# A change to a kernel

A Trainium2 kernel in raw Bass. Each change is traced through the code before it is run; then its result is given, and at the end why.

## The inputs

The reference program's inputs, by name, type and shape:

~~~text
L0_attn_x: float32 [8, 1024, 256]
L0_attn_W_dt: float32 [256, 256]
L0_attn_b_dt: float32 [256]
L0_attn_W_B: float32 [8, 256]
L0_attn_W_C: float32 [8, 256]
L0_attn_A_log: float32 [256, 8]
L0_attn_D_param: float32 [256]
L0_ffn_gate_w: float32 [15, 256]
L0_ffn_fc1_w: float32 [15, 512, 256]
L0_ffn_fc1_b: float32 [15, 512]
L0_ffn_geglu_mult: float32 [15, 256]
L0_ffn_fc2_w: float32 [15, 256, 256]
L0_ffn_fc2_b: float32 [15, 256]
L0_ffn_s_fc1_w: float32 [1024, 256]
L0_ffn_s_fc1_b: float32 [1024]
L0_ffn_s_geglu_mult: float32 [512]
L0_ffn_s_fc2_w: float32 [256, 512]
L0_ffn_s_fc2_b: float32 [256]
~~~

## The kernel

This version passes the check below. Parts that the changes do not touch are left out, as marked.

~~~python
from contextlib import ExitStack
import concourse.bass as bass
from concourse import mybir
F32 = mybir.dt.float32
I32 = mybir.dt.int32
U32 = mybir.dt.uint32
BF16 = mybir.dt.bfloat16
ALU = mybir.AluOpType
ACT = mybir.ActivationFunctionType
AX = mybir.AxisListType
ds = bass.ds
P = 128
# ... lines 13 to 20 left out
TOPK = 3
SLOTS = 4
# ... lines 23 to 25 left out
def model_kernel(nc, x, W_dt_t, b_dt, W_bc_t, A_log, D_param, gate_t, fc1_t, fc1_b, mult_t, fc2_t,
                 fc2_b, s_fc1_t, s_fc1_b, s_mult, s_fc2_t, s_fc2_b, out):
    NB, T, D = x.shape
    N = A_log.shape[1]
    E, F = mult_t.shape[1], mult_t.shape[0]
    FS = s_mult.shape[0]
    TOK = NB * T
    TILES = TOK // P
    KD = D // P
    XT = TOK * TOPK // P + E
# ... lines 36 to 41 left out
    GT = 4
    GROUPS = TILES // GT
    def group_rows(t, g):
        return t[ds(g * (GT * P), GT * P), :].rearrange("(i p) d -> p i d", p=P)
    x_rows = x.rearrange("b t d -> (b t) d")
    out_rows = out.rearrange("b t d -> (b t) d")
    x_skip = nc.dram_tensor("x_skip", (TOK, D), F32, kind="Internal").ap()
    x_mid = nc.dram_tensor("x_mid", (TOK, D), F32, kind="Internal").ap()
    x_norm = nc.dram_tensor("x_norm", (TOK, D), F32, kind="Internal").ap()
    row_choice = nc.dram_tensor("row_choice", (XT * P, 1), F32, kind="Internal").ap()
    choice_out = nc.dram_tensor("choice_out", (TOK * SLOTS + XT * P, D), F32, kind="Internal").ap()
    with ExitStack() as ctx:
        def sb(name, shape, dt=F32):
            return ctx.enter_context(nc.sbuf_tensor(name, shape, dt))
        phase_sems = []
        phase_no = [0]
        def sem(name):
            phase_sems.append(nc.alloc_semaphore(f"{name}_of{phase_no[0]}"))
            return phase_sems[-1]
        passed = ctx.enter_context(nc.semaphore("passed"))
        def settle(eng):
            eng.sem_inc(passed, 1)
        def wait(eng, signal, count):
            if not isinstance(count, int) or count > 0:
                eng.wait_ge(signal, count)
        def rounds(eng, n, body):
            body(0)
            with eng.Fori(1, n) as i:
                body(i)
        def steps(eng, n, body, unroll):
            rounds = n // unroll
            for c in range(unroll):
                body(0, c, c)
            with eng.Fori(1, rounds - 1) as it:
                for c in range(unroll):
                    body(it, c, it * unroll + c)
            for c in range(unroll):
                body(rounds - 1, c, (rounds - 1) * unroll + c)
        def pairwise(eng, n, body):
            for j in range(2):
                body(j, j)
            with eng.Fori(1, (n - 1) // 2) as it:
                for s in range(2):
                    body(it * 2 + s, s)
            for j in range((n - 1) // 2 * 2, n):
                body(j, j % 2)
        def end_phase():
            nc.clear_and_free_semaphores(list(phase_sems))
# ... lines 90 to 92 left out
        def sems(name, n=2):
            return [sem(f"{name}{i}") for i in range(n)]
        bank = ctx.enter_context(nc.psum_tensor("bank", [P, 8, 512], F32))
        arena_x = sb("arena_x", [P, KD * TOK])
        arena_dt = sb("arena_dt", [P, KD * TOK])
        xT = arena_x[:, :].rearrange("p (k t) -> p k t", k=KD)
        dtT = arena_dt[:, :].rearrange("p (k t) -> p k t", k=KD)
        w1 = arena_dt[:, 0:KD * E * 2 * F].rearrange("p (k e f) -> p k (e f)", k=KD, e=E)
        w2 = arena_x[:, 0:KD * E * D].rearrange("p (k e f) -> p k (e f)", k=KD, e=E)
        b1 = arena_x[:, KD * E * D:KD * E * D + E * 2 * F]
        ident = sb("ident", [P, P])
        ones = sb("ones", [P, P])
        minus_half = sb("minus_half", [P, 1])
        half = sb("half", [P, 8])
        expert_no = sb("expert_no", [P, E])
        out_of_bounds = sb("out_of_bounds", [P, 1], I32)
# ... lines 109 to 115 stand in the diff
            sw1, sb1, sw2, sb2 = weights
            xm = [sb(f"xm{s}", [P, GT, D]) for s in range(2)]
            xa = [sb(f"xa{s}", [P, GT, D]) for s in range(2)]
            xaT = [sb(f"xaT{s}", [P, KD, GN]) for s in range(2)]
            sgel = [sb(f"sgel{c}", [P, GN]) for c in range(2)]
            sglu = [sb(f"sglu{s}", [P, KS, GN]) for s in range(2)]
            (xa_turned, xaT_made, gate_done, x_done, gelu_made, glu_made, o_done, bias_in, acc_made) = [sem(name) for name in (
                "xa_turned", "xaT_made", "gate_done", "x_done", "gelu_made", "glu_made", "o_done", "bias_in",
                "acc_made")]
            xa_loaded, xm_loaded, stored = sems("xa_loaded"), sems("xm_loaded"), sems("sh_stored")
            sh.stored = stored
            def load_xa(sp, j, s):
                wait(sp, xa_turned, j - 1)
                sp.dma_start(xa[s][:], group_rows(x_norm, j + g0)).then_inc(xa_loaded[s], 16)
            def load_xm(sp, j, s):
                if not isinstance(j, int) or j > 1:
# ... lines 132 to 139 stand in the diff
                if not isinstance(j, int) or j > 1:
                    store(sp, j - 2, s)
                load_xm(sp, j, s)
            def move_last(sp):
                for j in (n - 2, n - 1):
                    store(sp, j, j % 2)
                for s in range(2):
                    sp.wait_ge(stored[s], 16 * len(range(s, n, 2)))
            def products(pe, weights_ready):
# ... lines 149 to 156 left out
                def fc1(j, s):
                    pe.wait_ge(xaT_made, j + 1)
                    for i in range(KS):
# ... lines 160 to 170 left out
                def fc2(j, s):
                    pe.wait_ge(glu_made, KS * (j + 1))
                    for p in range(2):
                        wait(pe, acc_made, 2 * (j - 1) + p + 1)
# ... lines 175 to 182 left out
                def body(j, s):
                    if not isinstance(j, int) or j + 1 < n:
                        turn(j + 1, 1 - s)
                    fc1(j, s)
                    if not isinstance(j, int) or j > 0:
                        fc2(j - 1, 1 - s)
                pairwise(pe, n, body)
                fc2(n - 1, (n - 1) % 2)
            def copy_xT(act, j, s):
                act.wait_ge(xa_turned, j + 1)
                wait(act, x_done, KS * (j - 1))
                act.activation(xaT[s][:], bank[:, 4:6, :], ACT.Copy).then_inc(xaT_made, 1)
            def gelus(act, j, s):
                for i in range(KS):
# ... lines 197 to 200 left out
                    act.activation(sgel[i % 2][:], bank[:, 2 * (i % 2), :], ACT.Gelu,
                                   bias=sb1[:, KS + i:KS + i + 1]).then_inc(gelu_made, 1)
            def glu_part(dve, j, s, i):
                c = j * KS + i
# ... lines 205 to 207 left out
                settle(dve)
                dve.scalar_tensor_tensor(sglu[s][:, i, :], bank[:, 2 * (i % 2) + 1, :], sb1[:, i:i + 1],
                                         sgel[i % 2][:], ALU.add, ALU.mult).then_inc(glu_made, 1)
            def glus(dve, j, s):
                for i in range(KS):
                    glu_part(dve, j, s, i)
            def add_out(dve, j, s):
                dve.wait_ge(xm_loaded[s], (j - s) * 8 + 16)
                dve.tensor_tensor(xm[s][:], xm[s][:], sb2[:].unsqueeze(1).to_broadcast([P, GT, D]), ALU.add)\
                   .then_inc(bias_in, 1)
                dve.wait_ge(bias_in, j + 1)
                for p in range(2):
                    dve.wait_ge(o_done, 2 * j + p + 1)
# ... lines 221 to 226 stand in the diff
        with ExitStack() as part:
            def sb(name, shape, dt=F32):
                return part.enter_context(nc.sbuf_tensor(name, shape, dt))
            a_neg = sb("a_neg", [P, KD, N])
            pick = sb("pick", [3 * Q, N, P], BF16)
            pick_c = sb("pick_c", [3 * Q, N], BF16)
            bc3 = sb("bc3", [3 * Q, TOK], BF16)
            c_tok = sb("c_tok", [P, TILES, N])
            iota_i = sb("iota_i", [P, E], I32)
            in_bounds = sb("in_bounds", [P, NORMS])
            weights_part = ExitStack()
            def sb(name, shape, dt=F32):
                return weights_part.enter_context(nc.sbuf_tensor(name, shape, dt))
# ... lines 240 to 247 left out
            def sb(name, shape, dt=F32):
                return load_part.enter_context(nc.sbuf_tensor(name, shape, dt))
# ... lines 250 to 260 left out
            c_loaded = sem("c_loaded")
            c_made = sem("c_made")
            c_a = sem("c_a")
            x_loaded, skip_stored = sems("x_loaded", 4), sems("skip_stored", 4)
            (projected, mag_made, e_made, l_made, pos_made, sp_made, top_made, rest_made, mid_made,
             parts_made, c_turned, c_kept) = [sem(n) for n in (
                 "projected", "mag_made", "e_made", "l_made", "pos_made", "sp_made", "top_made", "rest_made",
                 "mid_made", "parts_made", "c_turned", "c_kept")]
            tanh_made, dt_made, g_made = sem("tanh_made"), sem("dt_made"), sem("g_made")
            NG = 8
            GW = KD * TOK // NG
            (stats_made, aggregated, eps_added, rstd_made, xn_made, xn_turned, xT_written, dx_made,
             skip_made) = [sem(n) for n in (
                 "stats_made", "aggregated", "eps_added", "rstd_made", "xn_made", "xn_turned", "xT_written", "dx_made",
                 "skip_made")]
            with nc.Block() as block:
                @block.sync
                def _(sp):
                    sp.dma_start(wdt[:], W_dt_t.rearrange("(k p) e -> p k e", p=P)).then_inc(c_loaded, 16)
                    sp.wait_ge(c_made, 1)
# ... lines 281 to 288 left out
                    def load(g, c):
                        sp.dma_start(xin[c][:], group_rows(x_rows, g)).then_inc(x_loaded[c], 16)
                    for c in range(4):
                        load(c, c)
                    def step(it, c, g):
                        sp.wait_ge(skip_made, g + 1)
                        sp.dma_start(group_rows(x_skip, g), xin[c][:]).then_inc(skip_stored[c], 16)
                        sp.wait_ge(skip_stored[c], (g - c) * 4 + 16)
                        if not isinstance(g, int) or g + 4 < GROUPS:
                            load(g + 4, c)
                    steps(sp, GROUPS, step, 4)
                @block.gpsimd
                def _(pool):
                    pool.memset(wbc[:], 0.0).then_inc(c_made, 1)
                    pool.memset(ident[:], 0.0).then_inc(c_made, 1)
                    pool.memset(pick_f[:], 0.0).then_inc(c_made, 1)
                    pool.memset(ones[:], 1.0).then_inc(c_made, 1)
                    pool.memset(minus_half[:], -0.5).then_inc(c_made, 1)
                    pool.memset(half[:], 0.5).then_inc(c_made, 1)
                    pool.memset(tanh_bias[:], -DT_MID * SHARP / (DT_HALF + 1e-8)).then_inc(c_made, 1)
                    pool.memset(one_col[:], 1.0).then_inc(c_made, 1)
                    pool.iota(iota_i[:], pattern=[[1, E]], base=0, channel_multiplier=0).then_inc(c_made, 1)
                    pool.wait_ge(c_made, 9)
                    pool.affine_select(out=ident[:], in_=ident[:], compare_op=ALU.not_equal, fill=1.0,
                                       base=0, pattern=[[-1, P]], channel_multiplier=1).then_inc(c_made, 1)
                    for q in range(3):
                        pool.affine_select(out=pick_f[:], in_=pick_f[:], compare_op=ALU.not_equal, fill=1.0,
                                           base=-q * Q, pattern=[[-1, Q]], channel_multiplier=1).then_inc(c_made, 1)
                        pool.wait_ge(c_made, 11 + q)
                    pool.tensor_copy(expert_no[:], iota_i[:]).then_inc(c_made, 1)
                    pool.tensor_copy(pick[:], pick_f[:, 0:N].unsqueeze(2).to_broadcast([3 * Q, N, P]))\
                        .then_inc(c_made, 1)
                    pool.tensor_copy(pick_c[:], pick_f[:, N:2 * N]).then_inc(c_made, 1)
                    def rstds(g, s):
# ... lines 323 to 325 left out
                        pool.tensor_scalar(rstd[s][:], meanvar[s][:, :, 1], EPS, None, ALU.add).then_inc(eps_added, 1)
# ... lines 327 to 329 left out
                    def add_skip(g, c):
                        pool.wait_ge(dx_made, g + 1)
                        pool.tensor_tensor(xin[c][:], xin[c][:], dx[c % 2][:], ALU.add).then_inc(skip_made, 1)
                    def add_log(j, s):
# ... lines 334 to 337 left out
                        pool.tensor_tensor(dt_j, dt_j, mag[s][:], ALU.add).then_inc(sp_made, 1)
                    def step(it, c, g):
                        rstds(g, c % 2)
                        if not isinstance(g, int) or g > 0:
                            add_skip(g - 1, (c - 1) % 4)
                        if not isinstance(g, int) or g > 2:
                            add_log(g - 3, 1 - c % 2)
# ... lines 345 to 350 left out
                def _(dve):
# ... lines 352 to 406 left out
                    def step(it, c, g):
# ... lines 408 to 437 left out
                def _(pe):
                    pe.wait_ge(c_made, 16)
# ... lines 440 to 468 left out
                    def step(it, c, g):
                        s = c % 2
                        turn(g, s)
                        if not isinstance(g, int) or g > 3:
                            turn_c(g - 4)
                        if not isinstance(g, int) or g > 0:
                            project(g - 1, 1 - s)
# ... lines 476 to 480 left out
                def _(act):
# ... lines 482 to 489 left out
                    def copy_xT(g):
                        act.wait_ge(xn_turned, g + 1)
                        act.activation(xT[:, :, ds(g * CH, CH)], bank[:, 5:7, :], ACT.Copy).then_inc(xT_written, 1)
# ... lines 493 to 507 left out
                    def step(it, c, g):
                        copy_xT(g)
                        if not isinstance(g, int) or g > 1:
                            logs(g - 2, c % 2)
# ... lines 512 to 514 left out
                    act.wait_ge(sp_made, GROUPS)
# ... lines 516 to 526 left out
            def sb(name, shape, dt=F32):
                return fast_part.enter_context(nc.sbuf_tensor(name, shape, dt))
            TB = T // P
            PAIRS = TB // 2
# ... lines 531 to 537 left out
            tanh_made, decay_made, b_spread, b_copied, u_made = (
                sem("z_tanh"), sem("decay_made"), sem("b_spread"), sem("b_copied"), sem("u_made"))
            scanned, turned, y_added, sq_made, sq_summed = (
                sem("scanned"), sem("turned"), sem("y_added"), sem("sq_made"), sem("sq_summed"))
            norms_checked, bounds_clear, checked = sem("norms_checked"), sem("bounds_clear"), sem("checked")
            acc_loaded, acc_stored = sems("acc_loaded"), sems("acc_stored")
            UNITS = NB * N
            with nc.Block() as block:
                def units(eng, body):
                    def pair(it):
                        for bs in range(2):
                            for n in range(N):
                                body(it * 2 + bs, bs, n, it * (2 * N) + bs * N + n)
                    rounds(eng, NB // 2, pair)
                @block.scalar
                def _(act):
                    act.preload_act_table_set("exp_and_others")
                    def square(n, j):
# ... lines 556 to 558 left out
                        act.activation(sq[s][:], state[s][:, :, 0:T:SEG], ACT.Square).then_inc(sq_made, 1)
                    def body(b, bs, n, j):
                        s = n % 2
                        for hf in range(2):
                            act.wait_ge(b_spread, 2 * j + hf + 1)
                            wait(act, u_made, 2 * (j - 2) + hf + 1)
                            act.activation(b_all[s][hf][:], bank[:, hf, :], ACT.Copy).then_inc(b_copied, 1)
                        wait(act, scanned, j - 1)
                        settle(act)
                        for k in range(KD):
                            last = act.activation(decay[s][:, k, :],
                                                  dtT4[:, k, ds(b, 1), :].rearrange("p o t -> p (o t)"),
# ... lines 571 to 576 left out
                            square(n + N - 1, j - 1)
                    units(act, body)
                    square(N - 1, UNITS - 1)
                @block.gpsimd
                def _(pool):
                    def body(b, bs, n, j):
# ... lines 583 to 591 stand in the diff
                                gT[:, :, ds(b, 1), hf * TH:(hf + 1) * TH].rearrange("p k o t -> p k (o t)"),
                                b_all[s][hf][:].unsqueeze(1).to_broadcast([P, KD, TH]), ALU.mult).then_inc(u_made, 1)
                    units(pool, body)
                @block.tensor
                def _(pe):
                    def spread(b, n, j):
                        for hf in range(2):
                            wait(pe, b_copied, 2 * (j - 1) + hf + 1)
                            pe.matmul(bank[:, hf, :], pick[:, n, :],
                                      bc3v[:, ds(b, 1), hf * TH:(hf + 1) * TH].rearrange("r o t -> r (o t)"),
                                      start=True, stop=True).then_inc(b_spread, 1)
                    def turn(n, j):
                        s = n % 2
                        pe.wait_ge(scanned, j + 1)
                        for p in range(PAIRS):
                            wait(pe, y_added, PAIRS * (j - 1) + p + 1)
                            settle(pe)
# ... lines 609 to 613 left out
                            last.then_inc(turned, 1)
                    def add_squares(b, bs, n, j):
                        pe.wait_ge(sq_made, j + 1)
# ... lines 617 to 625 left out
                    def body(b, bs, n, j):
                        if not isinstance(j, int) or j + 2 < UNITS:
                            spread(b + (n + 2) // N, (n + 2) % N, j + 2)
                        turn(n, j)
                        if not isinstance(j, int) or j > 0:
                            if n == 0:
                                add_squares(b - 1, 1 - bs, N - 1, j - 1)
                            else:
                                add_squares(b, bs, n - 1, j - 1)
# ... lines 635 to 643 left out
                def _(dve):
# ... lines 645 to 652 left out
                    def add_y(b, bs, n, j):
# ... lines 654 to 656 left out
                        for p in range(PAIRS):
                            dve.wait_ge(turned, PAIRS * j + p + 1)
                            wait(dve, y_added, PAIRS * (j - 1) + p + 1)
# ... lines 660 to 689 left out
                def _(sp):
                    def rows_of(t, b):
                        return t[ds(b * T, T), :].rearrange("(i p) d -> p i d", p=P)
                    def load(b, bs, earlier):
                        if earlier:
                            sp.wait_ge(acc_stored[bs], (b - bs) * 8)
                        sp.dma_start(y_acc[bs][:], rows_of(x_skip, b)).then_inc(acc_loaded[bs], 16)
                    def store(b, bs):
                        sp.wait_ge(y_added, (b + 1) * (N * PAIRS))
                        sp.dma_start(rows_of(x_mid, b), y_acc[bs][:]).then_inc(acc_stored[bs], 16)
# ... lines 700 to 713 left out
            with nc.If(rescaled > 0):
                nc.all_engine_barrier()
                scan_part = ExitStack()
                def sb(name, shape, dt=F32):
                    return scan_part.enter_context(nc.sbuf_tensor(name, shape, dt))
# ... lines 719 to 730 left out
                z_made, tanh_z, dA_made, scanned = sems("z_made"), sems("tanh_z"), sems("dA_made"), sems("scanned")
                b_spread, c_spread, u_made, hc_made = sem("b_spread"), sem("c_spread"), sem("u_made"), sem("hc_made")
                decayed, h0_made, sq_made, sq_summed = sem("decayed"), sem("h0_made"), sem("sq_made"), sem("sq_summed")
                norm2_made, norm_made, eps_in, inv_made = sem("norm2_made"), sem("norm_made"), sem("eps_in"), sem("inv_made")
                scale_made, h0_in, dA_cut, y_made, last_kept = (sem("scale_made"), sem("h0_in"), sem("dA_cut"),
                                                                 sem("y_made"), sem("last_kept"))
# ... lines 737 to 745 left out
                with nc.Block() as block:
                    def segments(eng, body):
                        def pair(it):
                            for s in range(2):
                                body(it, s, it * 2 + s, SEG)
# ... lines 751 to 768 left out
                        def body(it, s, seg, L):
                            z = dA[s][:, 0:W * L]
                            act.wait_ge(z_made[s], it + 1)
                            act.activation(z, z, ACT.Tanh).then_inc(tanh_z[s], 1)
                            act.wait_ge(tanh_z[s], it + 1)
                            act.activation(z, z, ACT.Exp, scale=DA_HALF / SHARP).then_inc(dA_made[s], 1)
# ... lines 775 to 866 left out
                def sb(name, shape, dt=F32):
                    return turn_part.enter_context(nc.sbuf_tensor(name, shape, dt))
# ... lines 869 to 876 left out
                        def body(i):
                            wait(sp, x2_made, i)
                            sp.dma_start(xs[:], x_skip[ds(i * P, P), :]).then_inc(xs_loaded, 16)
                            sp.wait_ge(x2_made, i + 1)
                            sp.dma_start(x_mid[ds(i * P, P), :], x2[:]).then_inc(x2_stored, 16)
# ... lines 882 to 885 left out
                        def body(i):
                            wait(act, y_turned, i)
                            act.activation(ycp[:], xT[:, :, ds(i * P, P)], ACT.Copy).then_inc(y_copied, 1)
# ... lines 889 to 891 left out
                        def body(i):
                            pe.wait_ge(y_copied, i + 1)
                            wait(pe, x2_made, i)
                            for k in range(KD):
                                last = pe.transpose(bank[:, 0, k * P:(k + 1) * P], ycp[:, k, :], ident[:])
                            last.then_inc(y_turned, 1)
# ... lines 898 to 900 left out
                        def body(i):
                            dve.wait_ge(xs_loaded, 16 * (i + 1))
                            dve.wait_ge(y_turned, i + 1)
                            wait(dve, x2_stored, 16 * i)
                            dve.tensor_tensor(x2[:], xs[:], bank[:, 0, 0:D], ALU.add).then_inc(x2_made, 1)
# ... lines 906 to 908 left out
        with ExitStack() as part:
            def sb(name, shape, dt=F32):
                return part.enter_context(nc.sbuf_tensor(name, shape, dt))
            weight = sb("weight", [P, TILES, TOPK])
            row_i = sb("row_i", [P, TILES, TOPK], I32)
# ... lines 914 to 919 left out
            def sb(name, shape, dt=F32):
                return route_part.enter_context(nc.sbuf_tensor(name, shape, dt))
# ... lines 922 to 945 left out
            with nc.Block() as block:
                @block.sync
                def _(sp):
                    sp.dma_start(gate[:], gate_t.rearrange("(k p) e -> p k e", p=P)).then_inc(gate_loaded, 16)
                    def store(g, s):
                        sp.wait_ge(xn2_made, g + 1)
                        sp.dma_start(group_rows(x_norm, g), xn2[s][:]).then_inc(xn2_stored[s], 16)
                    def body(it, c, g):
                        wait(sp, xn2_made, g - 3)
                        sp.dma_start(x2[c][:], group_rows(x_mid, g)).then_inc(x2_loaded[c], 16)
                        if not isinstance(g, int) or g > 1:
                            store(g - 2, c % 2)
# ... lines 958 to 962 left out
                def _(pool):
# ... lines 964 to 970 left out
                    def pair(it):
# ... lines 972 to 990 left out
                def _(pe):
# ... lines 992 to 1001 left out
                    def pair(it):
# ... lines 1003 to 1017 left out
                def _(act):
                    act.preload_act_table_set("exp_and_others")
                    def pair(it):
                        for s in range(2):
                            g = it * 2 + s
                            act.wait_ge(xn2_turned, g + 1)
                            wait(act, logit_done, g - 1)
                            act.activation(xn2T[s][:], bank[:, 2 * s:2 * s + 2, :].rearrange("p b (i t) -> p (b i) t", t=D),
                                           ACT.Copy).then_inc(xn2T_made, 1)
# ... lines 1027 to 1031 left out
                def _(dve):
# ... lines 1033 to 1078 left out
                    def step(it, c, g):
                        s = c % 2
                        if not isinstance(g, int) or g + 1 < GROUPS:
                            measure(g + 1, (c + 1) % 4)
                        normalise(g, c)
                        if not isinstance(g, int) or g > 1:
                            copy_logits(g - 2, s)
                            three_best(g - 2, s)
# ... lines 1087 to 1096 left out
                    dve.wait_ge(kept, GROUPS)
# ... lines 1098 to 1117 left out
            def sb(name, shape, dt=F32):
                return rank_part.enter_context(nc.sbuf_tensor(name, shape, dt))
# ... lines 1120 to 1123 left out
            goes_on_made = sem("goes_on_made")
# ... lines 1125 to 1138 left out
            before = sb("before", [P, P])
            before_clear, before_made = sem("before_clear"), sem("before_made")
            r_pool, r_dve, r_pe, cleared = sem("r_pool"), sem("r_dve"), sem("r_pe"), sem("cleared")
            HT = TILES // 2
            with nc.Block() as block:
                @block.sync
                def _(sp):
                    sp.wait_ge(r_pool, 6)
                    sp.dma_start(row_choice.rearrange("(p j) o -> p (j o)", p=P), unused[:]).then_inc(cleared, 16)
                    sp.wait_ge(cleared, 16)
                @block.gpsimd
                def _(pool):
# ... lines 1151 to 1159 left out
                    pool.iota(unused_i[:], pattern=[[1, XT]], base=SLOTS * TOK, channel_multiplier=XT).then_inc(r_pool, 1)
# ... lines 1161 to 1174 left out
                def _(dve):
# ... lines 1176 to 1197 left out
                    for hf in range(2):
# ... lines 1199 to 1203 left out
                        chain(dve.tensor_tensor(r, r, bank[:, hf, 0:HT * E].rearrange("p (i e) -> p i e", e=E),
                                                ALU.add))
                    chain(dve.tensor_tensor(row_f[:], row_f[:], base[:].unsqueeze(1).to_broadcast([P, TILES, E]),
                                            ALU.add))
                    for k in range(TOPK):
                        chain(dve.tensor_tensor(one_row[:], row_f[:], chosen[:, :, k, :], ALU.mult))
                        chain(dve.tensor_reduce(picked[:, :, k], one_row[:], AX.X, ALU.add))
                    chain(dve.tensor_copy(row_i[:], picked[:]))
                    chain(dve.tensor_tensor(past[:], tile_no[:].unsqueeze(2).to_broadcast([1, XT, E]),
                                            tiles_to[0:1, :].unsqueeze(1).to_broadcast([1, XT, E]), ALU.is_ge))
                    chain(dve.tensor_reduce(exp_f[:], past[:], AX.X, ALU.add))
# ... lines 1215 to 1218 left out
            end_phase()
            def sb(name, shape, dt=F32):
                return part.enter_context(nc.sbuf_tensor(name, shape, dt))
            b2 = sb("b2", [P, E * D])
            shared_weights = (sb("sw1", [P, KD, 2 * FS]), sb("sb1", [P, 2 * KS]), sb("sw2", [P, KS, D]),
                              sb("sb2", [P, D]))
# ... lines 1225 to 1240 stand in the diff
            assert (G1 - 1) // 2 * 2 <= LOADS
            with nc.Block() as block:
                @block.sync
                def _(sp):
                    sh.load_xa(sp, 0, 0)
                    sp.dma_start(sw1[:], s_fc1_t.rearrange("(k p) f -> p k f", p=P)).then_inc(s_loaded, 16)
# ... lines 1247 to 1251 left out
                    def body(j, s):
                        sh.move(sp, j, s)
                    pairwise(sp, G1, body)
                    sh.move_last(sp)
                @block.gpsimd
                def _(pool):
                    pool.iota(choice_i[:], pattern=[[SLOTS * P, TILES], [1, TOPK]], base=0, channel_multiplier=SLOTS)\
                        .then_inc(c_made, 1)
# ... lines 1260 to 1280 stand in the diff
                        pe.wait_ge(s_loaded, 80)
                        pe.wait_ge(s_scaled, 1)
                    sh.products(pe, weights_ready)
                @block.scalar
                def _(act):
                    act.preload_act_table_set("gelu_and_others")
# ... lines 1287 to 1289 left out
                    def load_part(j):
                        at1, at2 = ds(j * W1P, W1P), ds(j * W2P, W2P)
# ... lines 1292 to 1295 left out
                    sh.copy_xT(act, 0, 0)
                    act.wait_ge(s_loaded, 80)
                    act.dma_start(wmul[:], mult_t.rearrange("(k p) e -> p k e", p=P)).then_inc(w_loaded, 16)
                    def body(j, s):
                        if not isinstance(j, int) or j + 1 < G1:
                            sh.copy_xT(act, j + 1, 1 - s)
                        if not isinstance(j, int) or j < LOADS:
                            load_part(j)
                        sh.gelus(act, j, s)
# ... lines 1305 to 1307 left out
                def _(dve):
# ... lines 1309 to 1311 left out
                    def body(j, s):
                        sh.glus(dve, j, s)
                        if not isinstance(j, int) or j > 0:
                            sh.add_out(dve, j - 1, 1 - s)
                    pairwise(dve, G1, body)
                    dve.wait_ge(w_loaded, (4 * LOADS + 1) * 16)
                    for k in range(KD):
                        rows_k = w2[:, k, :].rearrange("p (e d) -> p e d", e=E)
                        dve.tensor_tensor(rows_k, rows_k, wmul[:, k, :].unsqueeze(2).to_broadcast([P, E, D]),
                                          ALU.mult).then_inc(w_scaled, 1)
# ... lines 1322 to 1325 left out
            def sb(name, shape, dt=F32):
                return exp_part.enter_context(nc.sbuf_tensor(name, shape, dt))
# ... lines 1328 to 1341 left out
            ids_loaded, ids_turned, ids_made = sem("ids_loaded"), sem("ids_turned"), sem("ids_made")
            rt_made, slot_made = sem("rt_made"), sem("slot_made")
            xg_loaded, ye_stored = sems("xg_loaded", NB4), sems("ye_stored", NB4)
            (xg_turned, xgT_made, h_done, hid_made, gelu_made, glu_made, glu_turned, gluT_made, y_done,
             ye_made) = [sem(n) for n in ("xg_turned", "xgT_made", "h_done", "hid_made", "gelu_made", "glu_made",
                                          "glu_turned", "gluT_made", "ye_done", "ye_made")]
            with nc.Block() as block:
                @block.sync
                def _(sp):
                    sp.dma_start(row_ids[:], row_choice.rearrange("(q s p) o -> q s (p o)", s=2, p=P)).then_inc(ids_loaded, 16)
                    sp.wait_ge(ids_loaded, 16)
                @block.gpsimd
                def _(pool):
                    pool.wait_ge(ids_made, 3)
                    def gather(it, c, j):
                        wait(pool, xg_loaded[c], 16 * it)
                        pool.tensor_copy(rt[c][:], tokens[:, c % 2, ds(it * TR + c // 2, 1)]).then_inc(rt_made, 1)
# ... lines 1359 to 1361 left out
                        pool.indirect_dma_start(
                            out=xg[c][:], out_offset=None, in_=x_norm,
                            in_offset=bass.IndirectOffsetOnAxis(ap=rt[c][:, 0:1], axis=0)).then_inc(xg_loaded[c], 16)
                    def scatter(it, c, j):
                        wait(pool, ye_stored[c], 16 * it)
                        pool.tensor_copy(to_slot[c][:], ids[:, c % 2, ds(it * TR + c // 2, 1)]).then_inc(slot_made, 1)
# ... lines 1368 to 1370 left out
                        pool.indirect_dma_start(
                            out=choice_out, out_offset=bass.IndirectOffsetOnAxis(ap=to_slot[c][:, 0:1], axis=0),
                            in_=ye[c][:], in_offset=None).then_inc(ye_stored[c], 16)
# ... lines 1374 to 1376 left out
                    def step(it, c, j):
                        if not isinstance(j, int) or j + AHEAD < XT:
                            gather(it + (c + AHEAD) // NB4, (c + AHEAD) % NB4, j + AHEAD)
                        if not isinstance(j, int) or j > 0:
                            scatter(it if c else it - 1, (c - 1) % NB4, j - 1)
# ... lines 1382 to 1386 left out
                def _(pe):
# ... lines 1388 to 1427 left out
                    def step(it, c, j):
                        if not isinstance(j, int) or j + 2 < XT:
                            turn_x(c + 2, it + (c + 2) // NB4, j + 2)
                        if not isinstance(j, int) or j + 1 < XT:
                            fc1(c + 1, j + 1)
                        turn_glu(c, j)
                        if not isinstance(j, int) or j > 0:
                            fc2(c + 1, j - 1)
# ... lines 1436 to 1438 left out
                def _(act):
# ... lines 1440 to 1454 left out
                    def step(it, c, j):
# ... lines 1456 to 1466 left out
                def _(dve):
# ... lines 1468 to 1473 left out
                    def add_bias(c, j):
# ... lines 1475 to 1478 left out
                        dve.tensor_tensor(hid[s][:], bank[:, 2 + s, :], b1[:, ds(e_no * (2 * F), 2 * F)],
                                          ALU.add).then_inc(hid_made, 1)
                    def gate_glu(c, j):
# ... lines 1482 to 1485 left out
                        dve.tensor_tensor(glu[s][:], hid[s][:, 0:F], act_g[s][:], ALU.mult).then_inc(glu_made, 1)
                    def take_y(c, it, j):
                        e_no = dve.value_load(tile_expert[0:1, ds(j, 1)], min_val=0, max_val=E - 1)
                        dve.wait_ge(y_done, j + 1)
                        wait(dve, ye_stored[c % NB4], 16 * it)
                        dve.tensor_tensor(ye[c % NB4][:], bank[:, 6 + c % 2, 0:D], b2[:, ds(e_no * D, D)], ALU.add)\
# ... lines 1492 to 1494 left out
                    def step(it, c, j):
                        if not isinstance(j, int) or j + 1 < XT:
                            add_bias(c + 1, j + 1)
                        if not isinstance(j, int) or j > 0:
                            take_y(c + NB4 - 1, it if c else it - 1, j - 1)
                        if not isinstance(j, int) or j + 1 < XT:
                            gate_glu(c + 1, j + 1)
                    steps(dve, XT, step, NB4)
                    take_y(NB4 - 1, XT // NB4 - 1, XT - 1)
            exp_part.close()
            end_phase()
# ... lines 1506 to 1599 stand in the diff
    from concourse import mybir as _mybir
    from concourse.bass_utils import run_bass_kernel_spmd
    a = {k: np.asarray(v) for k, v in inputs.items()}
    laid = {
        "x": a["L0_attn_x"],
        "W_dt_t": a["L0_attn_W_dt"].T,
        "b_dt": a["L0_attn_b_dt"],
        "W_bc_t": np.concatenate([a["L0_attn_W_B"], a["L0_attn_W_C"]], axis=0).T,
# ... lines 1608 to 1632 left out
~~~

## The check

Each version is built for the chip and then run in the instruction-level simulator with its race detector on. The run must end, and the outputs must be finite and agree with the reference within bounds. A version can fail by a data race, a semaphore race, a deadlock, NaN or inf, wrong values, a read of memory that it has not written, or a refusal by the build. The simulator fills memory that was never written with NaN and refuses most reads of bytes that still belong to an earlier tile.

## Change 1, to the kernel above

~~~diff
--- before.py
+++ after.py
@@ -109,7 +109,7 @@
         KS = FS // P
         GN = GT * P
         G1 = 10
-        def shared_expert(phase_sb, weights, g0, n):
+        def shared_expert(phase_sb, weights, g0, n, to, summed_up=None):
             sh = Memory()
             def sb(name, shape):
                 return phase_sb(f"{name}_from{g0}", shape)
@@ -132,8 +132,11 @@
                     sp.wait_ge(stored[s], (j - s) * 8)
                 sp.dma_start(xm[s][:], group_rows(x_mid, j + g0)).then_inc(xm_loaded[s], 16)
             def store(sp, j, s):
-                sp.wait_ge(acc_made, 2 * (j + 1))
-                sp.dma_start(group_rows(x_mid, j + g0), xm[s][:]).then_inc(stored[s], 16)
+                if summed_up is None:
+                    sp.wait_ge(acc_made, 2 * (j + 1))
+                else:
+                    summed_up(sp, j)
+                sp.dma_start(group_rows(to, j + g0), xm[s][:]).then_inc(stored[s], 16)
             def move(sp, j, s):
                 if not isinstance(j, int) or j + 1 < n:
                     load_xa(sp, j + 1, 1 - s)
@@ -221,6 +224,7 @@
                     dve.tensor_tensor(xm[s][:, 2 * p:2 * p + 2, :], xm[s][:, 2 * p:2 * p + 2, :],
                                       bank[:, 6 + p, :].rearrange("p (i d) -> p i d", i=2), ALU.add)\
                        .then_inc(acc_made, 1)
+            sh.load_xm, sh.store, sh.xm = load_xm, store, xm
             (sh.load_xa, sh.move, sh.move_last, sh.products, sh.copy_xT, sh.gelus, sh.glu_part, sh.glus, sh.add_out) = (
                 load_xa, move, move_last, products, copy_xT, gelus, glu_part, glus, add_out)
             return sh
@@ -583,9 +587,8 @@
                         s = n % 2
                         for hf in range(2):
                             pool.wait_ge(b_copied, 2 * j + hf + 1)
-                            if hf == 0:
-                                wait(pool, turned, PAIRS * (j - 1))
-                                wait(pool, sq_made, j - 1)
+                            wait(pool, turned, PAIRS * (j - 2) + (hf + 1) * (PAIRS // 2))
+                            wait(pool, sq_made, j - 1)
                             settle(pool)
                             pool.tensor_tensor(
                                 state[s][:, :, hf * TH:(hf + 1) * TH],
@@ -1225,16 +1228,16 @@
             shared_part = ExitStack()
             def sb(name, shape, dt=F32):
                 return shared_part.enter_context(nc.sbuf_tensor(name, shape, dt))
-            sh = shared_expert(sb, shared_weights, 0, G1)
+            sh = shared_expert(sb, shared_weights, 0, G1, x_mid)
             sw1, sb1, sw2, sb2 = shared_weights
             smul = sb("smul", [P, KS])
             s_loaded, s_scaled = sem("s_loaded"), sem("s_scaled")
             wmul = sb("wmul", [P, KD, E])
-            to_row = [sb(f"to_row{s}", [P, TOPK], I32) for s in range(2)]
-            choice = [sb(f"choice{s}", [P, TOPK]) for s in range(2)]
+            to_row = [sb(f"to_row{c}", [P, TOPK], I32) for c in range(4)]
+            choice = [sb(f"choice{c}", [P, TOPK]) for c in range(4)]
             choice_i = sb("choice_i", [P, TILES, TOPK], I32)
             choice_all = sb("choice_all", [P, TILES, TOPK])
-            c_made, c_copied, c_sent = sem("c_made"), sems("c_copied"), sems("c_sent")
+            c_made, c_copied, c_sent = sem("c_made"), sem("c_copied"), sems("c_sent", 4)
             w_loaded, w_scaled = sem("w_loaded"), sem("w_scaled")
             LOADS = max(n for n in range(1, G1) if E * D % n == 0)
             W1P, W2P = E * 2 * F // LOADS, E * D // LOADS
@@ -1260,21 +1263,24 @@
                     pool.wait_ge(c_made, 1)
                     pool.tensor_copy(choice_all[:], choice_i[:]).then_inc(c_made, 1)
                     pool.wait_ge(c_made, 2)
-                    def pair(it):
-                        for s in range(2):
-                            wait(pool, c_sent[s], 48 * it)
-                            pool.tensor_copy(to_row[s][:], row_i[:, ds(it * 2 + s, 1), :].rearrange("p o k -> p (o k)"))
-                            pool.tensor_copy(choice[s][:], choice_all[:, ds(it * 2 + s, 1), :].rearrange("p o k -> p (o k)"))\
-                                .then_inc(c_copied[s], 1)
-                            pool.wait_ge(c_copied[s], it + 1)
-                            settle(pool)
-                            for k in range(TOPK):
-                                pool.indirect_dma_start(
-                                    out=row_choice, out_offset=bass.IndirectOffsetOnAxis(ap=to_row[s][:, k:k + 1], axis=0),
-                                    in_=choice[s][:, k:k + 1], in_offset=None).then_inc(c_sent[s], 16)
-                    rounds(pool, TILES // 2, pair)
-                    for s in range(2):
-                        pool.wait_ge(c_sent[s], 48 * (TILES // 2))
+                    def copy_rows(it, c, t):
+                        wait(pool, c_sent[c], 48 * it)
+                        pool.tensor_copy(to_row[c][:], row_i[:, ds(t, 1), :].rearrange("p o k -> p (o k)"))
+                        pool.tensor_copy(choice[c][:], choice_all[:, ds(t, 1), :].rearrange("p o k -> p (o k)"))\
+                            .then_inc(c_copied, 1)
+                    def step(it, c, t):
+                        if not isinstance(t, int) or t + 1 < TILES:
+                            copy_rows(it + (c + 1) // 4, (c + 1) % 4, t + 1)
+                        pool.wait_ge(c_copied, t + 1)
+                        settle(pool)
+                        for k in range(TOPK):
+                            pool.indirect_dma_start(
+                                out=row_choice, out_offset=bass.IndirectOffsetOnAxis(ap=to_row[c][:, k:k + 1], axis=0),
+                                in_=choice[c][:, k:k + 1], in_offset=None).then_inc(c_sent[c], 16)
+                    copy_rows(0, 0, 0)
+                    steps(pool, TILES, step, 4)
+                    for c in range(4):
+                        pool.wait_ge(c_sent[c], 48 * (TILES // 4))
                 @block.tensor
                 def _(pe):
                     def weights_ready():
@@ -1506,94 +1512,114 @@
             def sb(name, shape, dt=F32):
                 return part.enter_context(nc.sbuf_tensor(name, shape, dt))
             G2 = GROUPS - G1
+            assert G1 == 2 * (G2 - 1)
+            order = [0, 1, 2]
+            for j in range(2, G2 - 1):
+                order += [2 * j - 1, G1 + j - 2, 2 * j]
+            order += [G1 - 1, G1 + G2 - 3, G1 + G2 - 2, G1 + G2 - 1]
+            assert sorted(order) == list(range(GROUPS))
+            RING = 4
             Y3, TT = GT * TOPK * D, GT * D
-            y3 = [arena_x[:, s * Y3:(s + 1) * Y3].rearrange("p (i d) -> p i d", i=GT) for s in range(2)]
-            total = [arena_dt[:, s * TT:(s + 1) * TT].rearrange("p (i d) -> p i d", i=GT) for s in range(2)]
-            sh = shared_expert(sb, shared_weights, G1, G2)
-            y3_loaded, total_loaded, stored = sems("y3_loaded"), sems("total_loaded"), sems("stored")
+            y3 = [arena_x[:, c * Y3:(c + 1) * Y3].rearrange("p (i d) -> p i d", i=GT) for c in range(RING)]
+            total = [arena_dt[:, c * TT:(c + 1) * TT].rearrange("p (i d) -> p i d", i=GT) for c in range(RING)]
+            y3_loaded, total_loaded, stored = sems("y3_loaded", RING), sems("total_loaded", RING), sems("stored", RING)
             summed = [sem(f"summed{k}") for k in range(TOPK)]
+            def place(g):
+                return order.index(g)
+            def summed_up(eng, j):
+                eng.wait_ge(summed[TOPK - 1], GT * (place(G1 + j) + 1))
+            sh = shared_expert(sb, shared_weights, G1, G2, out_rows, summed_up)
             with nc.Block() as block:
                 @block.sync
                 def _(sp):
-                    def load(g, s):
-                        wait(sp, summed[TOPK - 1], GT * (g - 1))
+                    def load(q):
+                        g, c = order[q], q % RING
+                        wait(sp, summed[TOPK - 1], GT * (q - RING + 1))
                         for i in range(GT):
-                            choices = choice_out[ds((g * GT + i) * (P * SLOTS), P * SLOTS), :]
-                            sp.dma_start(y3[s][:, i, :],
+                            t = g * GT + i
+                            choices = choice_out[t * P * SLOTS:(t + 1) * P * SLOTS, :]
+                            sp.dma_start(y3[c][:, i, :],
                                          choices.rearrange("(p k) d -> p (k d)", k=SLOTS)[:, 0:TOPK * D])\
-                              .then_inc(y3_loaded[s], 16)
-                        if not isinstance(g, int) or g > 1:
-                            sp.wait_ge(stored[s], (g - s) * 8)
-                        if isinstance(g, int) and g >= G1:
-                            j = g - G1
-                            sp.wait_ge(sh.stored[j % 2], 16 * (j // 2 + 1))
-                        sp.dma_start(total[s], group_rows(x_mid, g)).then_inc(total_loaded[s], 16)
-                    def store(g, s):
-                        sp.wait_ge(summed[TOPK - 1], GT * (g + 1))
-                        sp.dma_start(group_rows(out_rows, g), total[s]).then_inc(stored[s], 16)
-                    load(0, 0)
-                    load(1, 1)
-                    with sp.Fori(1, G1 // 2) as it:
-                        for s in range(2):
-                            store(it * 2 + s - 2, s)
-                            load(it * 2 + s, s)
-                    for g in range(G1 // 2 * 2, GROUPS):
-                        store(g - 2, g % 2)
-                        load(g, g % 2)
-                    for s in range(2):
-                        store(GROUPS - 2 + s, s)
-                        sp.wait_ge(stored[s], 8 * GROUPS)
+                              .then_inc(y3_loaded[c], 16)
+                        if g < G1:
+                            wait(sp, stored[g % RING], 16 * (g // RING))
+                            sp.dma_start(total[g % RING], group_rows(x_mid, g)).then_inc(total_loaded[g % RING], 16)
+                    def store(g):
+                        sp.wait_ge(summed[TOPK - 1], GT * (place(g) + 1))
+                        sp.dma_start(group_rows(out_rows, g), total[g % RING]).then_inc(stored[g % RING], 16)
+                    for q in range(GROUPS):
+                        if q >= RING and order[q - RING] < G1:
+                            store(order[q - RING])
+                        load(q)
+                    for q in range(GROUPS - RING, GROUPS):
+                        if order[q] < G1:
+                            store(order[q])
+                    for c in range(RING):
+                        sp.wait_ge(stored[c], 16 * len(range(c, G1, RING)))
                 @block.gpsimd
                 def _(pool):
-                    sh.load_xa(pool, 0, 0)
-                    def body(j, s):
-                        sh.move(pool, j, s)
-                    pairwise(pool, G2, body)
+                    for j in range(2):
+                        sh.load_xm(pool, j, j)
+                    for j in range(2, G2):
+                        sh.store(pool, j - 2, j % 2)
+                        sh.load_xm(pool, j, j % 2)
                     sh.move_last(pool)
                 @block.tensor
                 def _(pe):
                     sh.products(pe, lambda: None)
                 @block.scalar
                 def _(act):
+                    sh.load_xa(act, 0, 0)
+                    sh.load_xa(act, 1, 1)
                     act.preload_act_table_set("gelu_and_others")
                     sh.copy_xT(act, 0, 0)
                     def body(j, s):
+                        if not isinstance(j, int) or j + 2 < G2:
+                            sh.load_xa(act, j + 2, s)
                         if not isinstance(j, int) or j + 1 < G2:
                             sh.copy_xT(act, j + 1, 1 - s)
                         sh.gelus(act, j, s)
                     pairwise(act, G2, body)
                 @block.vector
                 def _(dve):
-                    def add_choices(tiles):
-                        for t in tiles:
-                            if t % GT == 0:
-                                g, s = t // GT, t // GT % 2
-                                dve.wait_ge(total_loaded[s], (g - s) * 8 + 16)
-                                dve.wait_ge(y3_loaded[s], (g - s) * (8 * GT) + 16 * GT)
+                    def add_choices(places):
+                        for u in places:
+                            if u % GT == 0:
+                                q = u // GT
+                                g = order[q]
+                                dve.wait_ge(y3_loaded[q % RING], 16 * GT * (q // RING + 1))
+                                if g < G1:
+                                    dve.wait_ge(total_loaded[g % RING], 16 * (g // RING + 1))
                         for k in range(TOPK):
                             if k:
-                                dve.wait_ge(summed[k - 1], tiles[-1] + 1)
-                            for t in tiles:
-                                s, i = t // GT % 2, t % GT
+                                dve.wait_ge(summed[k - 1], places[-1] + 1)
+                            for u in places:
+                                q, i = u // GT, u % GT
+                                g = order[q]
+                                onto = total[g % RING] if g < G1 else sh.xm[(g - G1) % 2][:]
                                 dve.scalar_tensor_tensor(
-                                    total[s][:, i, :], y3[s][:, i, k * D:(k + 1) * D], weight[:, t, k:k + 1],
-                                    total[s][:, i, :], ALU.mult, ALU.add).then_inc(summed[k], 1)
-                    LATE = 2
-                    READY = TILES - 2 * GT
+                                    onto[:, i, :], y3[q % RING][:, i, k * D:(k + 1) * D],
+                                    weight[:, g * GT + i, k:k + 1], onto[:, i, :], ALU.mult, ALU.add)\
+                                   .then_inc(summed[k], 1)
+                    def upto(done, end):
+                        while done < end:
+                            n = min(2 if end - done <= 2 else GT, end - done)
+                            add_choices(range(done, done + n))
+                            done += n
+                        return done
                     done = 0
                     for j in range(G2):
+                        end = GT if j == 0 else 3 * GT if j == 1 else 3 * GT * j if j < G2 - 1 else TILES - 2 * GT
                         for i in range(KS):
                             sh.glu_part(dve, j, j % 2, i)
-                            if j > 1 and i == 0:
+                            if j > 0 and i < 2:
+                                done = upto(done, done + 2)
+                            if j > 1 and i == 2:
                                 sh.add_out(dve, j - 2, j % 2)
-                            upto = max(0, j * KS + i + 1 - LATE) * READY // (G2 * KS - LATE)
-                            if upto > done:
-                                add_choices(range(done, upto))
-                            done = upto
+                        done = upto(done, end)
                     for j in (G2 - 2, G2 - 1):
                         sh.add_out(dve, j, j % 2)
-                        add_choices(range(done, done + GT))
-                        done += GT
+                        done = upto(done, done + GT)
 def kernel(**inputs):
     import numpy as np
     import concourse.bacc as bacc
~~~

### Trace

1. The hunks in order.
 - `shared_expert` gains `to` and `summed_up`.
 - `store` waits either on `acc_made` or through `summed_up`, and writes `to`.
 - `sh` exports `load_xm`, `store` and `xm`.
 - The fast-scan pool wait on `turned` becomes one per half.
 - The first shared phase passes `x_mid`. The `to_row`/`choice` slots go from 2 to 4, with `c_sent` 4 and a single `c_copied`.
 - The row scatter is pipelined by one tile through `copy_rows` and `steps`.
 - The last phase gets `order`, `RING = 4`, four `y3` and four `total` slots. The late groups are summed in `sh.xm`, pool moves `xm`, ACT loads `xa`, and the DVE schedule is new.

2. Sizes. `bank[:, 6 + p, :]` split with i=2 gives D=256, so KD=2. `bank[:, hf, :]` holds TH=512 columns, so T=1024 and PAIRS=4. `assert G1 == 2 * (G2 - 1)` with G1=10 gives G2=6, GROUPS=16, TILES=64, TOK=8192. `arena_x` has 16384 floats per partition, and four `y3` slots take 4*3072=12288. Four `total` slots take 4096 of 16384. Both fit. `to_row` and `choice` grow by only a few bytes.

3. Scan wait. Does `wait(pool, turned, PAIRS * (j - 2) + (hf + 1) * (PAIRS // 2))` free the half that is overwritten? At j=2 the waits are 2 and 4: two pairs of unit 0 for half 0, four for half 1. At j=16 they are 58 and 60, matching unit 14. At j=0 and 1 the counts are at most 0 and are skipped. `sq_made` is still awaited at j-1. The lines showing each pair's columns are left out. On ascending pairs the halves match.

4. Scatter. Is a slot refilled early? `copy_rows(1, 0, 4)` runs in step t=3 and waits `c_sent[0] >= 48`, all three DMAs of tile 0. In the loop, c=3 fills slot 0 for it+1 and waits 48*(it+1). At t=63 the integer guard skips the copy. `wait_ge(c_copied, t + 1)` covers tile t even though t+1 was queued, since one engine increments it in order. The final waits are 48*16 per slot. This closes with full counts and no partial DMA sum.

5. Order list. `[0,1,2]`, then `[3,10,4]`, `[5,11,6]`, `[7,12,8]`, then `[9,13,14,15]`: sixteen distinct groups. Places of 10..15 are 4, 7, 10, 13, 14, 15, so `summed_up` waits 20, 32, 44, 56, 60, 64.

6. SP ring. At q=4 it stores group 0 after summed 4, then loads `y3[0]`. Group 4 at q=5 waits `stored[0] >= 16`, and store(0) was issued at q=4. Group 9 at q=12 waits `stored[1] >= 32`, from stores of 1 and 5, both issued by then. The last store is group 9. The final counts are 48, 48, 32, 32, which fit groups 0..9. No cycle here.

7. ACT loads. `load_xa` 0 and 1 have no positive wait. In body j, load j+2 waits `xa_turned >= j + 1`, which `copy_xT(j)` already met. `pairwise` with n=6 runs 0,1, then 2,3, then 4,5, and loads end at 5. Each slot's load follows the transposes that read it.

8. Pool moves. `store(0)` waits summed 20, then `load_xm(2)` waits `stored[0] >= 16`. On DVE, 20 is reached in j=2, before add_out(2) at j=4. Store 1 needs 32, reached in j=3, store 2 needs 44 in j=4, and store 3 needs 56 in j=5. Loads 4 and 5 follow. PE `fc2(j - 1)` needs add_out(j-2), which comes in DVE body j after glu parts fed by the earlier `fc1(j)`. No deadlock appears.

9. DVE schedule. j=0 ends at 4. j=1 takes 4-6, 6-8, 8-12. j=2 takes 12-14, 14-16, then `sh.add_out(dve, 0, 0)` at i=2, then 16-20 and 20-24. Places 16..19 are group 10, so `onto = sh.xm[0][:]`. The wanted program order holds: add_out(0) precedes them. Similarly add_out(1) precedes 28..31, add_out(2) precedes 40..43, and add_out(3) precedes 52..55.

10. Is the completion of add_out ordered with the new read of `xm`? Writer: `dve.tensor_tensor(xm[s][:, 2 * p:2 * p + 2, :], ...).then_inc(acc_made, 1)`. Reader at k=0: `scalar_tensor_tensor(onto[:, i, :], ..., onto[:, i, :], ...)`. `add_choices` waits `y3_loaded`, and `total_loaded` only when g < G1. `if k:` excludes any wait on `summed` at k=0. In the last phase `acc_made` is no longer awaited by the pool store, and the DVE does not await it; only PE's fc2 awaits it.

11. Can another wait cover it? `y3_loaded[0] >= 128` at q=4 comes from loads issued after summed 4, which was reached before add_out(0). A further glu_part after i=2, if KS exceeds 3, waits on the hidden and gelu products of fc1(2, i). PE issues those before fc2(1), the place where `acc_made` is awaited, so that chain does not carry add_out's completion. Lines 205-207 are left out, and nothing printed there names `acc_made`. `settle` only increments `passed`.

12. The closing part is barer. After the loop, `sh.add_out(dve, 4, 0)` issues p=0, waits `o_done >= 10`, and issues p=1, taking `acc_made` to 10. Next is `upto(56, 60)`, group 14. Its wait is `y3_loaded[2] >= 256`, whose load(14) depended on summed >= 44, long before. The k=0 operations then read rows 0, 1, 2, 3 of `xm[0]`. Rows 2 and 3 were written by the immediately preceding add_out instruction, with only the row 0 and row 1 operations between. No semaphore joins them. Group 15 repeats this on `xm[1]`.

13. Does queue order suffice? The Trainium skill's VectorE page says the DRAIN does not make a same-engine read after write safe, and that AWS's compiler treats one as needing a semaphore. The kernel follows this: `dve.wait_ge(bias_in, j + 1)` stands between the bias add and the accumulate, and `summed[k - 1]` between successive k. An intervening operation may hide stale data on silicon, but it is not a semaphore edge for a race detector.

14. In the old version the pool DMA waited on `acc_made` and `total` arrived through `total_loaded`. The move to `sh.xm` drops both without a DVE wait in their place. The later store is safe with respect to `summed` at k=2, so the exposed pair is the accumulate and the k=0 sum.

15. Ring counts, order and space close. The unordered read after write on `xm` exists on every schedule, first at group 10 and most plainly at group 14. The forecast is a data race on SBUF, with the remaining doubt being how strictly same-engine pairs are judged.

Verdict before the run: it fails with a data race (chance of passing: 17 in 100).

### Result

The version failed with a data race.

~~~text
RaceCondition: Single-core race (core 0)
READ(xm0_from10) without proper synchronization with prior op WRITE(xm0_from10) which is DVE instruction #2122, but this READ is only synchronized with DVE instructions through #2121.
Prior Instruction I-13714 : DVE TensorTensor wait:S[o_done_of8]>=1 out=[dt.float32@xm0_from10_set:[[1024, 128], [1, 512]]] in=[dt.float32@xm0_from10_set:[[1024, 128], [1, 512]], dt.float32@bank_set+3072:[[4096, 128], [1, 512]]] op=AluOpType.add  update:S[acc_made_of8]++1
Current Instruction I-13723 : DVE TensorScalarPtr wait:S[y3_loaded0_of8]>=128 out=[dt.float32@xm0_from10_set:[[1024, 128], [1, 256]]] in=[dt.float32@arena_x_set:[[16384, 128], [1, 256]], dt.float32@weight_set+120:[[192, 128], [1, 1]], dt.float32@xm0_from10_set:[[1024, 128], [1, 256]]] op0=AluOpType.mult reverse0=False op1=AluOpType.add reverse1=False apply_transpose=False is_tensor_scalar_addr=False is_scalar_tensor_tensor=True is_tensor_tensor_scan=False negate_second_output=False  update:S[summed0_of8]++1
~~~

## Trying a fix

Steps 10 and 14 of the trace found it. The write is `add_out` for group 10, p=0 (`o_done` >= 1, `bank` + 3072); the read is the k=0 sum, `weight` + 120, waiting only for `y3_loaded0` >= 128. DVE #2122 needs an `acc_made` wait, exported through `sh` for groups 10 to 15.

~~~diff
--- before.py
+++ after.py
@@ -225,5 +225,5 @@
                                       bank[:, 6 + p, :].rearrange("p (i d) -> p i d", i=2), ALU.add)\
                        .then_inc(acc_made, 1)
-            sh.load_xm, sh.store, sh.xm = load_xm, store, xm
+            sh.load_xm, sh.store, sh.xm, sh.acc_made = load_xm, store, xm, acc_made
             (sh.load_xa, sh.move, sh.move_last, sh.products, sh.copy_xT, sh.gelus, sh.glu_part, sh.glus, sh.add_out) = (
                 load_xa, move, move_last, products, copy_xT, gelus, glu_part, glus, add_out)
@@ -1591,4 +1591,6 @@
                                 if g < G1:
                                     dve.wait_ge(total_loaded[g % RING], 16 * (g // RING + 1))
+                                else:
+                                    dve.wait_ge(sh.acc_made, 2 * (g - G1 + 1))
                         for k in range(TOPK):
                             if k:
~~~

Each late group now waits for 2, 4, 6, 8, 10 or 12 counts of `acc_made` before its first sum, covering both halves of `xm`. The matching `add_out` precedes every such wait in DVE order, so no wait depends on a later increment there. A group's second chunk follows the same wait. The pool store inherits the order through `summed`. The main doubt is a fault later in the last phase that this stop hid; the counts recounted there close. Chance of passing: 91 in 100.

The patched version passed the check.

The check confirms the pair `acc_made` and k=0 sum, and reports no further fault; the patched version was not run on a chip. The patch cures the fault and keeps the whole change. It gives up one small overlap: rows 0 and 1 of `xm` now also wait for the p=1 accumulate, which writes rows 2 and 3. By the code, groups 11 to 15 have the same gap, though no message names them, and the same `else` branch mends it. Two sentences of the try need correcting: DVE #2122 is the write, so the wait belongs before the read that follows it; and each late group is summed in one chunk of four places, so none has a second chunk.

## Why change 1 failed

The rule is on the VectorE page of the Trainium skill, and the message reports its breach: queue order alone does not make a same-engine read after write safe. Before the change the late groups went out and came back by DMA. `store` waited on `acc_made`, and SP waited on `sh.stored` before reloading through `total_loaded`, on which the DVE waited.

That page also measured that one intervening DVE operation removes the stale read, and the p=1 accumulate intervenes at group 10, so harm on a chip is unclear and not run.

The trace in hindsight. Steps 10 and 11 decided it, and they hold: the k=0 sum reads `xm` with no wait on `acc_made`, and neither `y3_loaded` nor PE's wait in `fc2(1)` carries the accumulate's completion. Step 11 rested partly on left-out lines 205-207, and step 3 on unseen column ranges. The result settles the doubt in step 15 about how same-engine pairs are judged: for two DVE instructions the checker demands a wait or an explicit drain even with another DVE instruction between. The patched version keeps the scan waits, scatter and rings and passes with them, though no run tested those hunks alone.

To carry over. When a change makes an engine read in place a buffer that formerly went out and came back by DMA, check that the first new read waits for the completion of its last writer, on the writer's own semaphore or through a chain of waits that carries it; even where writer and reader share the Vector queue, such a wait or an explicit drain must stand between them.
